# A change to a kernel

A Trainium2 kernel in raw Bass. Each change is traced through the code before it is run; then its result is given, and at the end why.

## The inputs

The reference program's inputs, by name, type and shape:

~~~text
x: float32 [2, 256, 256]
ctx_1024: float32 [2, 4096, 256]
mask_BxS2_bk0: bool [2, 4096]
mask_BxS2_ik0: int32 [2, 4096]
L0_xattn_Wq: float32 [256, 256]
L0_xattn_bq: float32 [256]
L0_xattn_Wk: float32 [256, 256]
L0_xattn_bk: float32 [256]
L0_xattn_Wv: float32 [256, 256]
L0_xattn_bv: float32 [256]
L0_xattn_Wo: float32 [256, 256]
L0_xattn_bo: float32 [256]
L0_attn_scale1: float32 [256]
L0_attn_scale2: float32 [256]
L0_attn_gamma: float32 [256]
L0_attn_qkv_w: float32 [768, 256]
L0_attn_proj_w: float32 [256, 256]
L0_attn_proj_b: float32 [256]
L0_attn_conv1_w: float32 [512, 256]
L0_attn_conv1_b: float32 [512]
L0_attn_conv2_w: float32 [256, 512]
L0_attn_conv2_b: float32 [256]
L0_ffn_w1_w: float32 [1024, 256]
L0_ffn_w1_s: float32 [1024]
L0_ffn_w2_w: float32 [1024, 256]
L0_ffn_w2_s: float32 [1024]
L0_ffn_h1_w: float32 [1024, 1024]
L0_ffn_h1_s: float32 [1024]
L0_ffn_h2_w: float32 [1024, 1024]
L0_ffn_h2_s: float32 [1024]
L0_ffn_w3_w: float32 [256, 1024]
L0_ffn_w3_s: float32 [256]
L1_xattn_Wq: float32 [256, 256]
L1_xattn_bq: float32 [256]
L1_xattn_Wk: float32 [256, 256]
L1_xattn_bk: float32 [256]
L1_xattn_Wv: float32 [256, 256]
L1_xattn_bv: float32 [256]
L1_attn_Wq: float32 [256, 256]
L1_attn_Wk: float32 [256, 256]
L1_attn_Wv: float32 [256, 256]
L1_attn_gamma: float32 [1]
L1_ffn_gate_w: float32 [8, 256]
L1_ffn_w_gate: float32 [8, 128, 256]
L1_ffn_w_up: float32 [8, 128, 256]
L1_ffn_w_down: float32 [8, 256, 128]
L2_xattn_Wq: float32 [256, 256]
L2_xattn_bq: float32 [256]
L2_xattn_Wk: float32 [256, 256]
L2_xattn_bk: float32 [256]
L2_xattn_Wv: float32 [256, 256]
L2_xattn_bv: float32 [256]
L2_attn_W_k: float32 [256, 256]
L2_attn_W_v: float32 [256, 256]
L2_attn_W_o: float32 [256, 256]
L2_ffn_router_w: float32 [256, 8]
L2_ffn_router_b: float32 [8]
L2_ffn_routed_w1: float32 [8, 256, 128]
L2_ffn_routed_w3: float32 [8, 256, 128]
L2_ffn_routed_w2: float32 [8, 128, 256]
L2_ffn_shared_w1: float32 [2, 256, 128]
L2_ffn_shared_w3: float32 [2, 256, 128]
L2_ffn_shared_w2: float32 [2, 128, 256]
L3_xattn_q_w: float32 [256, 256]
L3_xattn_q_b: float32 [256]
L3_xattn_k_w: float32 [256, 256]
L3_xattn_k_b: float32 [256]
L3_xattn_v_w: float32 [256, 256]
L3_xattn_v_b: float32 [256]
L3_attn_Wq: float32 [256, 256]
L3_attn_Wk: float32 [256, 256]
L3_attn_Wv: float32 [512, 256]
L3_attn_Wg: float32 [512, 256]
L3_attn_Wo: float32 [256, 512]
L3_attn_gnorm_w: float32 [128]
L3_ffn_wq: float32 [256, 256]
L3_ffn_bq: float32 [256]
L3_ffn_wk: float32 [256, 256]
L3_ffn_bk: float32 [256]
L3_ffn_wv: float32 [256, 256]
L3_ffn_bv: float32 [256]
L3_ffn_wo: float32 [256, 256]
L3_ffn_bo: float32 [256]
L3_ffn_ln1_g: float32 [256]
L3_ffn_ln1_b: float32 [256]
L3_ffn_ln2_g: float32 [256]
L3_ffn_ln2_b: float32 [256]
L3_ffn_wr: float32 [256, 8]
L3_ffn_w1: float32 [8, 256, 1024]
L3_ffn_b1: float32 [8, 1024]
L3_ffn_w2: float32 [8, 1024, 256]
L3_ffn_b2: float32 [8, 256]
~~~

## The kernel

This version passes the check below. Parts that the changes do not touch are left out, as marked.

~~~python
from contextlib import ExitStack
import numpy as np
import concourse.bass as bass
from concourse import mybir
ALU = mybir.AluOpType
ACT = mybir.ActivationFunctionType
F32 = mybir.dt.float32
BF16 = mybir.dt.bfloat16
U8 = mybir.dt.uint8
I32 = mybir.dt.int32
AX = mybir.AxisListType.X
T = 512
KEYS = 4096
BIG = float(2 ** 30)
PACK = {
    "c": [("ident", 128), ("triu", 128), ("iota8", 32), ("ones", 128)],
    "s0": [("Wq", 512), ("Wk", 512), ("Wv", 512), ("Wo", 512), ("bq", 2), ("bk", 2), ("bv", 2), ("bo", 256)],
    "s1": [("qkv", 1536), ("proj", 512), ("conv1", 1024), ("conv2", 1024), ("s1", 2), ("s2", 2),
           ("gamma", 256), ("pb", 256), ("c1b", 4), ("c2b", 256), ("bd16", 128)],
    "s2": [("w1", 2048), ("w2", 2048), ("w3", 2048), ("w1s", 8), ("w2s", 8), ("h1s", 8), ("h2s", 8), ("w3s", 256)],
    "s2h": [(f"h{i}", 1024) for i in range(16)],
    "s3": [("Wq", 512), ("Wk", 512), ("Wv", 512), ("bq", 2), ("bk", 2), ("bv", 256)],
# ... lines 23 to 35 left out
def places():
    at, where, span = 0, {}, {}
    for stage, entries in PACK.items():
        start = at
        for name, cols in entries:
            where[stage, name] = (at - start, cols)
            at += cols
        span[stage] = (start, at - start)
    return where, span, at
WHERE, SPAN, TOTAL = places()
class Queue:
    def __init__(self, sem):
        self.sem, self.ops, self.n, self.seen, self.pending = sem, [], 0, {}, []
    def __call__(self, fn, *deps):
        need = {}
        for s, v in flat(deps) + self.pending:
            if v > max(self.seen.get(s, 0), need.get(s, 0)):
                need[s] = v
        self.pending = []
        self.seen.update(need)
        self.n += 1
        self.ops.append((list(need.items()), fn))
        return (self.sem, self.n)
    def now(self):
        return (self.sem, self.n)
    def emit(self, eng):
        for waits, fn in self.ops:
            for s, v in waits:
                eng.wait_ge(s, v)
            fn().then_inc(self.sem, 1)
def flat(deps):
    out = []
    for d in deps:
        if d is None:
            continue
        if isinstance(d, list):
            out += flat(d)
        else:
            out.append(d)
    return out
class Ring:
    def __init__(self, slots):
        self.slots, self.free, self.i = slots, [None] * len(slots), 0
    def take(self):
        k = self.i % len(self.slots)
        self.i += 1
        return k, self.slots[k], self.free[k]
    def give(self, k, tok):
        self.free[k] = tok
def perceiver(nc, pack, x_in, ctx_n, ctx_t, mask0, mask1, out, only=(0, 99)):
    with ExitStack() as ctx:
        def sb(name, shape, dt=F32):
            return ctx.enter_context(nc.sbuf_tensor(name, shape, dt))
        PS = ctx.enter_context(nc.psum_tensor("PS", [128, 8, 512], F32))
        CT = sb("CT", [128, 2, 8192])
        CN = sb("CN", [128, 64, 256])
        X = sb("X", [128, 4, 256])
        H = sb("H", [128, 4, 256])
        HT = sb("HT", [128, 2, 512])
        CST = sb("CST", [128, SPAN["c"][1]])
        SM = sb("SM", [128, 1200])
        AR = sb("AR", [128, 15640])
        CNf = CN[:].rearrange("p a b -> p (a b)")
        CTf = CT[:].rearrange("p a b -> p (a b)")
        sems = {n: ctx.enter_context(nc.semaphore("s_" + n)) for n in ("pe", "dve", "act", "pool")}
        PE, DV, AC, PL = (Queue(sems[n]) for n in ("pe", "dve", "act", "pool"))
        V, A, G, TE = nc.vector, nc.scalar, nc.gpsimd, nc.tensor
        SP = []
        count = [0]
        def load(dst, src, *deps):
            count[0] += 1
            s = ctx.enter_context(nc.semaphore(f"d{count[0]}"))
            SP.append((flat(deps), dst, src, s))
            return (s, 16)
        sm_at = [0]
        def fence():
            sm_at[0] = 0
            now = [q.now() for q in (PE, DV, AC, PL) if q.n]
            for q in (PE, DV, AC, PL):
                q.pending = list(now)
            return now
        def sm(*shape):
            n = int(np.prod(shape))
            a = SM[:, sm_at[0]:sm_at[0] + n]
            sm_at[0] += n
            if len(shape) == 2:
                a = a.rearrange("p (a b) -> p a b", b=shape[1])
            if len(shape) == 3:
                a = a.rearrange("p (a b c) -> p a b c", b=shape[1], c=shape[2])
            return a
        def view(base, off, *shape):
            n = int(np.prod(shape))
            a = base[:, off:off + n]
            if len(shape) == 2:
                a = a.rearrange("p (a b) -> p a b", b=shape[1])
            if len(shape) == 3:
                a = a.rearrange("p (a b c) -> p a b c", b=shape[1], c=shape[2])
            if len(shape) == 4:
                a = a.rearrange("p (a b c d) -> p a b c d", b=shape[1], c=shape[2], d=shape[3])
            return a
        def weights(stage, base, off, *deps, shapes=()):
            start, n = SPAN[stage]
            tok = load(base[:, off:off + n], pack[:, start:start + n], *deps)
            got = {}
            for name, cols in PACK[stage]:
                o, c = WHERE[stage, name]
                got[name] = base[:, off + o:off + o + c]
            return got, tok
        def mat(a, kt):
            return a.rearrange("p (k o) -> p k o", k=kt)
        def tok(i):
            return slice(i * 128, i * 128 + 128)
        def mms(*jobs):
            def go():
                for o, l, r, a, z in jobs:
                    last = TE.matmul(o, l, r, start=a, stop=z, skip_group_check=True)
                return last
            return go
        def sum_jobs(o, pairs, first=True, final=True):
            n = len(pairs)
            return [(o, l, r, first and k == 0, final and k == n - 1) for k, (l, r) in enumerate(pairs)]
        cst, t_cst = weights("c", CST, 0)
        ident = cst["ident"]
        PB = Ring([0, 1, 2, 3, 4, 5])
        t_x = load(X[:], x_in.rearrange("b (i p) d -> p (b i) d", p=128))
        def bank():
            k, b, dep = PB.take()
            return k, PS[:, b, :], dep
        both = [0]
        def copy(o, i, *deps):
            both[0] ^= 1
            if both[0]:
                return DV(lambda: V.tensor_copy(o, i), *deps)
            return AC(lambda: A.copy(o, i), *deps)
        def to_T(src, dst, deps, post=None):
# ... lines 171 to 173 left out
                def go(i=i, ps=ps):
                    TE.transpose(ps[:, 0:128], src[:, i, 0:128], ident)
                    return TE.transpose(ps[:, 128:256], src[:, i, 128:256], ident)
# ... lines 177 to 186 left out
        def rsqrt(dst, src, scale, eps, *deps):
            t = DV(lambda: V.tensor_scalar(dst, src, scale, eps, ALU.mult, ALU.add), *deps)
            t = DV(lambda: V.reciprocal(dst, dst), t)
            return AC(lambda: A.activation(dst, dst, ACT.Sqrt), t)
        def norm_rows(src, dst, deps, eps=1e-5):
            st, mv, rs = sm(4, 6), sm(4, 2), sm(4)
            ts = []
            for i in range(4):
                t = DV(lambda i=i: V.bn_stats(st[:, i, :], src[:, i, :]), deps)
                ts.append(DV(lambda i=i: V.bn_aggr(mv[:, i, :], st[:, i, :]), t))
            t = rsqrt(rs, mv[:, :, 1], 1.0, eps, ts)
            return [DV(lambda i=i: V.tensor_scalar(dst[:, i, :], src[:, i, :], mv[:, i, 0:1], rs[:, i:i + 1],
                                                   ALU.subtract, ALU.mult), t) for i in range(4)]
        def rms_rows(src, dst, junk, deps):
            ss, rs = sm(4), sm(4)
            ts = [AC(lambda i=i: A.activation(junk[:, i, :], src[:, i, :], ACT.Square, accum_out=ss[:, i:i + 1]), deps)
                  for i in range(4)]
            t = rsqrt(rs, ss, 1.0, 0.0, ts)
            return [DV(lambda i=i: V.tensor_scalar(dst[:, i, :], src[:, i, :], rs[:, i:i + 1], None, ALU.mult),
                       t, ts[i]) for i in range(4)]
        def add_to_x(ps, i, n, t):
            v = X[:, i:i + n, :].rearrange("p a b -> p (a b)")
            return DV(lambda: V.tensor_tensor(v, ps, v, ALU.add), t)
        def add_row_x(row, *deps):
            return [PL(lambda i=i: G.tensor_tensor(X[:, i, :], X[:, i, :], row, ALU.add), *deps) for i in range(4)]
        def xattn(stage, W, t_w, scale, t_ct, t_cn, masks, last):
            hs = norm_rows(X, H, t_x_now[0])
            t_ht = to_T(H, HT, hs)
            Wq, Wk, Wv = (mat(W[k], 2) for k in ("Wq", "Wk", "Wv"))
            S = [view(AR, 4096 * k, KEYS) for k in range(2)]
            PTR = Ring([view(AR, 8192 + 512 * k, 512) for k in range(4)])
            QT, Q2 = view(AR, 8192, 2, 512), view(AR, 9216, 2, 512)
            OT, CX = HT, H[:].rearrange("p a b -> p (a b)").rearrange("p (k t) -> p k t", k=2)
# ... lines 220 to 236 left out
            for m in range(2):
# ... lines 238 to 241 left out
                t_q2.append(t)
            q_done = PE.now()
            t_s, s_free, mx, nb, rs, ri = {}, [None, masks[1] if masks else None], sm(4), sm(4), sm(4), sm(4)
            t_pt_first = q_done
            def scores(i):
                b = i // 2
                ts = []
                for c in range(8):
# ... lines 250 to 266 left out
                    ts.append(t)
                if masks and i == 1:
                    masks.append(masks_next(DV.now()))
                t = DV(lambda: V.tensor_reduce(mx[:, i:i + 1], S[i % 2], AX, ALU.max), ts)
                t = DV(lambda: V.tensor_scalar(nb[:, i:i + 1], mx[:, i:i + 1], -1.0, None, ALU.mult), t)
# ... lines 272 to 278 left out
            for i in range(4):
# ... lines 280 to 282 left out
                O = PS[:, 6 + i % 2, 0:256]
                def turn(c, i=i):
                    k, ps, free = bank()
                    def go():
                        for y in range(4):
                            u = c * 4 + y
                            l = TE.transpose(ps[:, y * 128:y * 128 + 128], S[i % 2][:, u * 128:u * 128 + 128], ident)
                        return l
                    t = PE(go, free, t_s[i])
                    kk, pt, pfree = PTR.take()
                    t = copy(pt, ps, t, pfree, t_pt_first)
                    PB.give(k, t)
                    return kk, pt, t
                nxt = [turn(0), turn(1)]
                for c in range(8):
# ... lines 298 to 300 left out
                    jobs = [(O, pt[:, y * 128:y * 128 + 128], CN[:, b * 32 + c * 4 + y, :],
                             c == 0 and y == 0, c == 7 and y == 3) for y in range(4)]
                    t = PE(mms(*jobs), t, t_cn[b * 2 + c // 4], o_free[i % 2])
                    PTR.give(kk, t)
# ... lines 305 to 329 left out
        QN = HT
        OB = H
        t_x_now = [t_x]
        W0, t_w0 = weights("s0", AR, 12288)
        MB = view(AR, 10240, 2048).bitcast(BF16)
        MW = [view(AR, 4096, 1024).bitcast(I32), view(AR, 14600, 1024).bitcast(I32)]
        MU = [w.bitcast(U8) for w in MW]
# ... lines 337 to 346 left out
        def bounds(b, *deps):
            return DV(lambda: V.tensor_scalar(MB, MU[b], 2 * BIG, -BIG, ALU.mult, ALU.add), t_mu[b], *deps)
# ... lines 349 to 352 left out
        if only[0] > 0:
            f = f + flat([t_x, t_w0, t_cst, t_mu, t_ct, t_cn])
            for q in (PE, DV, AC, PL):
                q.pending = list(f)
        def stage_1(f):
# ... lines 358 to 360 left out
            Y, Z = view(AR, o, 4, 256), view(AR, o + 1024, 4, 256)
            ZT = HT
            OT = view(AR, o + 2048, 2, 512)
            QF = view(AR, o + 3072, 2, 512)
            KV = view(AR, o + 4096, 4, 512)
            HD = view(AR, o + 6144, 4, 512)
            KM = view(AR, o + 6144, 2, 2, 128)
            KS = view(AR, o + 6656, 2, 2, 128)
            tmp = view(AR, o + 7168, 2, 512)
            qkv, proj, conv1, conv2 = mat(W["qkv"], 2), mat(W["proj"], 2), mat(W["conv1"], 2), mat(W["conv2"], 4)
            def scaled(col):
                def post(dst, ps, kt, t):
                    return DV(lambda: V.tensor_scalar(dst, ps, col[:, kt:kt + 1], 16.0 + 1e-6, ALU.mult, ALU.mult),
                              t, t_w)
                return post
# ... lines 376 to 449 left out
        def stage_2(f):
# ... lines 451 to 466 left out
            ring = Ring([view(AR, 8192 + 1024 * k, 8, 128) for k in range(4)])
            over = PE.now()
            src, dst = hA, hB
            for layer in range(2):
# ... lines 471 to 494 left out
        def stage_3(f):
            W, t_w = weights("s3", AR, 12288, f)
            t_x_now[0] = None
            xattn("s3", W, t_w, 1.0, t_ct, t_cn, [], None)
            return fence()
        if only[0] <= 3 <= only[1]:
            f = stage_3(f)
        def stage_4(f):
# ... lines 503 to 505 left out
            FT, GT = view(AR, 2048, 2, 512), view(AR, 3072, 2, 512)
            HV = view(AR, 4096, 4, 256)
            P, PT = view(AR, 5120, 4, 256), view(AR, 6144, 4, 256)
# ... lines 509 to 537 left out
                def go(i=i, ps=ps):
                    TE.transpose(ps[:, 0:128], P[:, i, 0:128], ident)
                    return TE.transpose(ps[:, 128:256], P[:, i, 128:256], ident)
# ... lines 541 to 555 left out
        def first_of_max(src, *deps):
            top, w, m, oh = sm(4), sm(4, 8), sm(4), sm(4, 8)
            up = lambda a: a.unsqueeze(2).to_broadcast([128, 4, 8])
            t = DV(lambda: V.tensor_reduce(top, src, AX, ALU.max), *deps)
            t = DV(lambda: V.tensor_tensor(w, src, up(top), ALU.is_equal), t)
            t = DV(lambda: V.tensor_tensor(w, w, cst["iota8"].rearrange("p (a b) -> p a b", b=8), ALU.mult), t)
            t = DV(lambda: V.tensor_reduce(m, w, AX, ALU.max), t)
            t = DV(lambda: V.tensor_tensor(oh, w, up(m), ALU.is_equal), t)
            return oh, top, t
# ... lines 565 to 578 left out
        def rows8(R, dst, *deps):
            k, ps, free = bank()
            def go():
                for i in range(4):
                    l = TE.transpose(ps[0:8, tok(i)], R[:, i, :], ident)
                return l
            t = PE(go, free, *deps)
            t = DV(lambda: V.tensor_copy(dst, ps[0:8, :]), t)
            PB.give(k, t)
            return t
        def up8(a):
            return a.unsqueeze(2).to_broadcast([128, 4, 8])
        def experts(W, n, n_gated, RT, t_rt, t_ht, work, gate_first):
# ... lines 592 to 597 left out
            def down(e, hk, h, t):
                wd = W[f"d{e}"]
                jobs = [(acc[i], h[:, tok(i)], wd, e == 0 and i % 2 == 0, e == n - 1) for i in range(4)]
                t = PE(mms(*jobs), t)
                h_r.give(hk, t)
                return t
# ... lines 604 to 643 left out
        def stage_5(f):
            W, t_w = weights("s5", AR, 0, f)
            t_ht = to_T(H, HT, norm_rows(X, H, None))
            lg, t = logits8(mat(W["gate"], 2), None, t_ht, t_w)
            oh, top, t = first_of_max(lg, t)
            rw, R = sm(4), sm(4, 8)
            t = AC(lambda: A.activation(rw, top, ACT.Sigmoid), t)
            t = DV(lambda: V.tensor_tensor(R, oh, up8(rw), ALU.mult), t)
            RT = AR[0:8, 8000:8512]
            t = rows8(R, RT, t)
            experts(W, 8, 8, RT, t, t_ht, 8600, True)
            return fence()
        if only[0] <= 5 <= only[1]:
            f = stage_5(f)
        def stage_6(f):
            W, t_w = weights("s6", AR, 12288, f)
            xattn("s6", W, t_w, 4.0, t_ct, t_cn, [], None)
            return fence()
        if only[0] <= 6 <= only[1]:
            f = stage_6(f)
        def heads_max(QA, kcols, nch, width, g, b, MX, NM, *deps):
# ... lines 665 to 677 left out
            for i in range(2):
                nm = NM[:, i, :].rearrange("p (j r) -> p j r", j=4)[:, :, 16]
                out_ts.append(DV(lambda i=i, nm=nm: V.tensor_reduce(nm, MX[:, i, :, 0:nch], AX, ALU.max), ts))
            last_mm = PE.now()
            for i in range(2):
                k, ps, free = bank()
# ... lines 684 to 689 left out
        def heads_mix(QA, krow, vrow, nkt, g, b, CTX, PTR, cb, *deps):
            C = PS[:, 6 + cb % 2, 0:256]
            pend = []
            def pv(kt, jj, kk, pt, t):
                jobs = []
                for y in range(2):
                    j = 2 * jj + y
                    h = 4 * g + j
                    jobs.append((C[32 * j:32 * j + 32, :], vrow(kt)[:, 17 * h:17 * h + 32], pt[:, y, :],
                                 kt == 0, kt == nkt - 1))
                t = PE(mms(*jobs), t, c_free[cb % 2])
                PTR.give(kk, t)
                return t
# ... lines 703 to 718 left out
            t = DV(lambda: V.tensor_copy(CTX[:, g, b * 256:b * 256 + 256], C), t)
            c_free[cb % 2] = t
            return t
        c_free = [None, None]
        pair_i = [0]
        def pair():
            k = pair_i[0] % 3
            pair_i[0] += 1
            return k, PS[:, 2 * k:2 * k + 2, :], [PB.free[2 * k], PB.free[2 * k + 1]]
        def give_pair(k, t):
            PB.free[2 * k] = PB.free[2 * k + 1] = t
        def heads_norm(CTX, RC, dsel, t_c):
            ts = []
            for g in range(4):
                k, ps, free = bank()
                t = PE(mms((ps, dsel, CTX[:, g, :], True, True)), free, t_c)
                t = DV(lambda g=g, ps=ps: V.reciprocal(RC[:, g % 2, :], ps), t)
                PB.give(k, t)
                ts.append(DV(lambda g=g: V.tensor_tensor(CTX[:, g, :], CTX[:, g, :], RC[:, g % 2, :], ALU.mult), t))
            return ts
        def values(W_, HTs, n, vrow, row, t_dep, t_ones):
            k, ps, free = bank()
            t = PE(mms(*sum_jobs(ps[:, 0:256], [(HTs[kt], W_[:, kt, :]) for kt in range(2)])), free, t_dep)
            o = vrow(n)[:, 0:272].rearrange("p (h r) -> p h r", r=17)[:, :, 0:16]
            p = ps[:, 0:256].rearrange("p (h r) -> p h r", r=16)
            if row is None:
                t = DV(lambda: V.tensor_copy(o, p), t, t_ones)
            else:
                t = DV(lambda: V.tensor_tensor(o, p, row.rearrange("p (h r) -> p h r", r=16), ALU.add), t, t_ones)
            PB.give(k, t)
            return t
        def stage_7(f):
            W, t_w = weights("s7", AR, 0, f)
            o = SPAN["s7"][1]
            KA, QA, CTX = view(AR, o, 4, 512), view(AR, o + 2048, 4, 512), view(AR, o + 4096, 4, 512)
            VP = view(AR, o + 6144, 4, 288)
            PTR = Ring([view(AR, o + 7296 + 512 * k, 2, 256) for k in range(3)])
            QP, SQ = view(AR, o + 8832, 512), view(AR, o + 9344, 512)
            BD = view(AR, o + 8832, 4, 128)
            RC = view(AR, o + 7296, 2, 512)
            Wkp, Wk, Wvp, Wo = mat(W["Wkp"], 2), mat(W["Wk"], 2), mat(W["Wvp"], 2), mat(W["Wo"], 4)
            t_ones = PL(lambda: G.memset(VP, 1.0))
            t_ht = to_T(H, HT, norm_rows(X, H, None))
            t_a = []
# ... lines 763 to 789 left out
            for b in range(2):
                for g in range(4):
                    t_c.append(heads_mix(QA, lambda kt, b=b, g=g: KA[:, g, tok(2 * b + kt)],
                                         lambda kt, b=b: VP[:, 2 * b + kt, :], 2, g, b, CTX, PTR, 4 * b + g, t_a, tv))
            t_n = heads_norm(CTX, RC, W["dsel"], [t_c, PE.now()])
            AO = QA
            ts = []
# ... lines 797 to 810 left out
        def stage_8(f):
# ... lines 812 to 819 left out
            t = DV(lambda: V.tensor_tensor(oh2, oh2, oh1, ALU.add), t)
            t2 = DV(lambda: V.tensor_tensor(ex, lg, up8(top), ALU.subtract), t)
            t2 = AC(lambda: A.activation(ex, ex, ACT.Exp), t2)
            t = DV(lambda: V.tensor_tensor(R, ex, oh2, ALU.mult), t2, t)
# ... lines 824 to 826 left out
            RT = AR[0:8, 9000:9512]
# ... lines 828 to 832 left out
        def stage_9(f):
            W, t_w = weights("s9", AR, 0, f)
            o = SPAN["s9"][1]
            ROWS = (0, 0, 0, 1, 1, 2)
            COLS = (0, 1, 2, 0, 1, 0)
            VP = view(CNf, 0, 32, 288)
            KSL = [view(CNf, 9216 + 2048 * k, 2048).bitcast(BF16) for k in range(3)]
            KSL.append(view(AR, o, 2048).bitcast(BF16))
            o += 2048
            QS = view(AR, o, 4096).bitcast(BF16).rearrange("p (h t) -> p h t", h=16)
            o += 4096
            QP = view(AR, o, 1536).bitcast(BF16).rearrange("p (s m t) -> p s m t", s=3, m=2)
            o += 1536
            PTR = Ring([view(AR, o + 1024 * k, 4, 256) for k in range(3)])
            KST = Ring([view(AR, o + 1536 * k, 1536).bitcast(BF16).rearrange("p (s t) -> p s t", s=3)
                        for k in range(2)])
            o += 3072
            RT = Ring([view(AR, o + 512 * k, 512) for k in range(2)])
            CXR = Ring([view(AR, o + 1024 + 256 * k, 256) for k in range(2)])
            o += 1536
            MM = view(AR, o, 256).bitcast(BF16).rearrange("p (a i r) -> p a i r", a=2, i=2)
            MI = view(AR, o + 256, 64).bitcast(I32)
            MB = view(AR, o + 320, 32).bitcast(BF16)
            IDB = view(AR, o + 352, 64).bitcast(BF16)
            assert o + 416 <= 15640
            Wq, Wk, Wv = mat(W["Wq"], 2), mat(W["Wk"], 2), mat(W["Wv"], 2)
            kd = nc.dram_tensor("k_parts", (3, 2, 256, KEYS), BF16, kind="Internal").ap()
            qd = nc.dram_tensor("q_parts", (3, 256, 512), BF16, kind="Internal").ap()
            md = nc.dram_tensor("mask_row", (2, KEYS), BF16, kind="Internal").ap()
            t_mi = load(MI.rearrange("p (b t) -> p b t", b=2), mask1.rearrange("b (p t) -> p b t", p=128), f)
            t_mb = DV(lambda: V.tensor_scalar(MB, MI, 0.0, -1e30, ALU.is_gt, ALU.mult), t_mi)
            t_md = load(md.rearrange("b (p t) -> p b t", p=128), MB.rearrange("p (b t) -> p b t", b=2), t_mb)
            t_idb = DV(lambda: V.tensor_copy(IDB, ident))
            t_init = [PL(lambda: G.memset(VP, 1.0)), DV(lambda: V.memset(MM, 0.0))]
            t_init.append(DV(lambda: V.memset(MM[:, :, :, 96], 1.0), t_init[1]))
            t_rows = [DV(lambda: V.memset(QS[96:99], 0.0))]
            t_rows.append(DV(lambda: V.memset(QS[96:97], 1.0), t_rows[0]))
            for ks in KSL:
                t_rows.append(DV(lambda ks=ks: V.memset(ks[96:99], -1.0)))
            def split(x, parts, bias, scale, t, *deps):
                rk, r, rf = RT.take()
                ta = DV(lambda: V.tensor_scalar(r, x, bias, scale, ALU.add, ALU.mult), t, rf)
                t1 = AC(lambda: A.copy(parts[0], r), ta, *deps)
                t2 = DV(lambda: V.tensor_tensor(r, r, parts[0], ALU.subtract), t1)
                t3 = AC(lambda: A.copy(parts[1], r), t2, *deps)
                t4 = PL(lambda: G.tensor_tensor(parts[2], r, parts[1], ALU.subtract), t3, *deps)
                RT.give(rk, t4)
                return ta, [t1, t3, t4]
            t_kd = {}
            for b in range(2):
                for m in range(2):
                    for c in range(4):
                        sk, st, sf = KST.take()
                        ts = []
                        for y in range(2):
                            s0 = b * KEYS + c * 1024 + y * 512
                            k, ps, free = bank()
                            t = PE(mms(*sum_jobs(ps, [(Wk[:, kt, tok(m)], CT[:, kt, s0:s0 + 512])
                                                      for kt in range(2)])), free, t_w)
                            ta, tt = split(ps, [st[:, s, y * 512:y * 512 + 512] for s in range(3)],
                                           W["bk"][:, m:m + 1], 1.0, t, sf)
                            PB.give(k, ta)
                            ts += tt
                        t = load(kd[:, b, m * 128:m * 128 + 128, c * 1024:c * 1024 + 1024].rearrange("s p t -> p s t"),
                                 st, ts)
                        KST.give(sk, t)
                        t_kd.setdefault((b, m), []).append(t)
            t_stage = KST.free
            hs = norm_rows(X, H, None)
            t_ht = to_T(H, HT, hs)
            tq = []
            for m in range(2):
                k, ps, free = bank()
                t = PE(mms(*sum_jobs(ps, [(Wq[:, kt, tok(m)], HT[:, kt, :]) for kt in range(2)])), free, t_ht)
                ta, tt = split(ps, [QP[:, s, m, :] for s in range(3)], W["bq"][:, m:m + 1], 0.25, t)
                PB.give(k, ta)
                tq += tt
            t = [load(qd[s].rearrange("(m p) t -> p m t", p=128), QP[:, s], tq) for s in range(3)]
            t_qs = [load(QS[16 * r:16 * r + 16], qd[s].rearrange("(h d) t -> d h t", d=16), t)
                    for r, s in enumerate(COLS)]
            def values_of(b, n, *deps):
                s0 = b * KEYS + n * 128
                return values(Wv, [CT[:, kt, s0:s0 + 128] for kt in range(2)], n, lambda n: VP[:, n, :], W["bv"],
                              list(deps), t_init)
            ksem = [ctx.enter_context(nc.semaphore(f"ks{k}")) for k in range(4)]
            kuse = [0, 0, 0, 0]
            t_ks = {}
            heads = [(b, h) for b in range(2) for h in range(16)]
            def fetch(n, *deps):
                b, h = heads[n]
                k = n % 4
                for r, s in enumerate(ROWS):
                    SP.append((flat([t_kd[b, h // 8], t_rows, list(deps)]), KSL[k][16 * r:16 * r + 16],
                               kd[s, b, 16 * h:16 * h + 16, :], ksem[k]))
                SP.append((flat([t_md, t_rows]), KSL[k][96:97], md[b:b + 1, :], ksem[k]))
                kuse[k] += 1
                t_ks[n] = (ksem[k], 16 * 7 * kuse[k])
            for n in range(4):
                fetch(n)
            t_v = [values_of(0, n) for n in range(32)]
            MX, mxs = sm(2, 2, 8), sm(2, 2)
            P1 = Ring([0, 1])
            P1.free = [PB.free[0], PB.free[1]]
            ST = Ring([2, 4])
            ST.free = [[PB.free[2], PB.free[3]], [PB.free[4], PB.free[5]]]
            CB = Ring([6, 7])
            t_red, t_aux, t_st = {}, {}, {}
            mm_free = [None, None]
            def best(n, u):
                b, h = heads[n]
                i, c = u // 8, u % 8
                k, bk, free = P1.take()
                ps = PS[:, bk, :]
                t = PE(mms((ps, QS[0:97, h, tok(2 * b + i)], KSL[n % 4][0:97, c * 512:c * 512 + 512], True, True)),
                       free, t_ks[n], t_qs, t_rows)
                t = DV(lambda: V.tensor_reduce(MX[:, n % 2, i, c:c + 1], ps, AX, ALU.max), t, t_red.get((n - 2, "all")))
                P1.give(k, t)
                t_red.setdefault(n, []).append(t)
            def best_rows(n):
                b, h = heads[n]
                a = n % 2
                m = mxs[:, a, :]
                t = DV(lambda: V.tensor_reduce(m, MX[:, a], AX, ALU.max), t_red[n])
                t_red[n, "all"] = t
                t = DV(lambda: V.tensor_copy(MM[:, a, :, 97], m), t, t_init, mm_free[a])
                t = DV(lambda: V.tensor_tensor(MM[:, a, :, 98], m, MM[:, a, :, 97], ALU.subtract), t)
                k, bk, free = P1.take()
                pb = PS[:, bk, 0:128].bitcast(BF16)
                def go():
                    TE.transpose(pb[:, 0:128], MM[:, a, 0, :], IDB)
                    return TE.transpose(pb[:, 128:256], MM[:, a, 1, :], IDB)
                t = PE(go, free, t, t_idb)
                mm_free[a] = t
                t = DV(lambda: V.tensor_copy(QS[96:99, h, b * 256:b * 256 + 256], pb[96:99, :]), t)
                P1.give(k, t)
                t_aux[n] = t
            def finish_head(n, cb, ck, t):
                b, h = heads[n]
                C = PS[:, cb, 0:256]
                xk, cx, xf = CXR.take()
                t = AC(lambda: A.copy(cx, C), t, xf)
                CB.give(ck, t)
                k, bk, free = P1.take()
                ps = PS[:, bk, 0:34].rearrange("p (i r) -> p i r", i=2)
                t = PE(mms(*[(ps[:, i, :], cx[:, tok(i)], W["sum17"], True, True) for i in range(2)]), free, t)
                CXR.give(xk, t)
                ri = sm(2)
                t = DV(lambda: V.reciprocal(ri, ps[:, :, 16]), t)
                for i in range(2):
                    x = X[:, 2 * b + i, 16 * h:16 * h + 16]
                    t = DV(lambda i=i, x=x: V.scalar_tensor_tensor(out=x, in0=ps[:, i, 0:16], scalar=ri[:, i:i + 1],
                                                                   in1=x, op0=ALU.mult, op1=ALU.add), t, hs)
                P1.give(k, t)
            for n in range(2):
                for u in range(16):
                    best(n, u)
            best_rows(0)
            pend = []
            late = None
            def mix(n, s, kk, pt, t, cb, ck, cf):
                h = heads[n][1]
                jobs = [(PS[32 * y:32 * y + 32, cb, 0:256], VP[:, 4 * s + y, 17 * h:17 * h + 32], pt[:, y, :],
                         s == 0, s == 7) for y in range(4)]
                t = PE(mms(*jobs), t, cf, t_v)
                PTR.give(kk, t)
                return t
            for n in range(32):
                b, h = heads[n]
                if n == 16:
                    while pend:
                        args = pend.pop(0)
                        t = mix(*args)
                        if args[1] == 7:
                            finish_head(args[0], args[5], args[6], t)
                    over = PE.now()
                    t_v = []
                    for m in range(32):
                        k, bk, free = P1.take()
                        ps = PS[:, bk, 0:256]
                        s0 = KEYS + m * 128
                        t = PE(mms(*sum_jobs(ps, [(CT[:, kt, s0:s0 + 128], Wv[:, kt, :]) for kt in range(2)])), free)
                        ov = VP[:, m, 0:272].rearrange("p (h r) -> p h r", r=17)[:, :, 0:16]
                        t = DV(lambda ov=ov, ps=ps: V.tensor_tensor(
                            ov, ps.rearrange("p (h r) -> p h r", r=16),
                            W["bv"].rearrange("p (h r) -> p h r", r=16), ALU.add), t, over)
                        P1.give(k, t)
                        t_v.append(t)
                ck, cb, cf = CB.take()
                for s in range(8):
                    k, bk, free = ST.take()
                    jobs = [(PS[:, bk + y // 2, (y % 2) * 256:(y % 2) * 256 + 256],
                             KSL[n % 4][0:99, (4 * s + y) * 128:(4 * s + y) * 128 + 128],
                             QS[0:99, h, b * 256:b * 256 + 256], True, True) for y in range(4)]
                    t = PE(mms(*jobs), free, t_aux[n])
                    st = t
                    kk, pt, pf = PTR.take()
                    t = AC(lambda bk=bk, pt=pt: A.activation(
                        pt, PS[:, bk:bk + 2, :].rearrange("p a (c q) -> p (a c) q", c=2), ACT.Exp), t, pf, t_stage)
                    ST.give(k, t)
                    pend.append((n, s, kk, pt, t, cb, ck, cf))
                    if n + 2 < 32:
                        best(n + 2, 2 * s)
                        best(n + 2, 2 * s + 1)
                    if s == 1 and n + 1 < 32:
                        best_rows(n + 1)
                    if late and s == 2:
                        finish_head(*late)
                        late = None
                    if len(pend) > 2:
                        args = pend.pop(0)
                        t = mix(*args)
                        if args[1] == 7:
                            late = (args[0], args[5], args[6], t)
                if n + 4 < 32:
                    fetch(n + 4, st)
            while pend:
                args = pend.pop(0)
                t = mix(*args)
                if args[1] == 7:
                    if late:
                        finish_head(*late)
                    late = (args[0], args[5], args[6], t)
            finish_head(*late)
            return fence()
        if only[0] <= 9 <= only[1]:
            f = stage_9(f)
        def stage_10(f):
            W, t_w = weights("s10", AR, 0, f)
            B0 = CNf
            RQ, RK = view(B0, 0, 2, 512), view(B0, 1024, 2, 512)
            VV, GG, OO = view(B0, 2048, 4, 512), view(B0, 4096, 4, 512), view(B0, 6144, 4, 512)
            AT = view(B0, 8192, 8, 512)
            OT = view(B0, 12288, 4, 512)
            tA, tB = view(B0, 14336, 512), view(B0, 14848, 512)
            t_ht = to_T(H, HT, norm_rows(X, H, None))
            cos = W["cos"].unsqueeze(1).to_broadcast([128, 2, 256])
            sin = W["sin"].unsqueeze(1).to_broadcast([128, 2, 256])
            ts, td = [], None
            for (a, s, dst, sc) in (("Wq", "Wqs", RQ, 0.125), ("Wk", "Wks", RK, 1.0)):
                wa, ws = mat(W[a], 2), mat(W[s], 2)
                for m in range(2):
                    k1, p1, f1 = bank()
                    k2, p2, f2 = bank()
                    t1 = PE(mms(*sum_jobs(p1, [(wa[:, kt, tok(m)], HT[:, kt, :]) for kt in range(2)])), f1, t_ht, t_w)
                    t2 = PE(mms(*sum_jobs(p2, [(ws[:, kt, tok(m)], HT[:, kt, :]) for kt in range(2)])), f2)
                    v2 = lambda p: p.rearrange("p (b t) -> p b t", b=2)
                    t1 = DV(lambda p=p1: V.tensor_tensor(v2(tA), v2(p), cos, ALU.mult), t1, td)
                    PB.give(k1, t1)
                    t2 = DV(lambda p=p2: V.tensor_tensor(v2(tB), v2(p), sin, ALU.mult), t2, td)
                    PB.give(k2, t2)
                    t = DV(lambda: V.tensor_tensor(tA, tA, tB, ALU.add), t1, t2)
                    td = DV(lambda m=m, dst=dst, sc=sc: V.tensor_scalar(dst[:, m, :], tA, sc, None, ALU.mult), t)
                    ts.append(td)
            tv, tg = [], []
            wv, wg = mat(W["Wv"], 2), mat(W["Wg"], 2)
            for i in range(4):
                k, ps, free = bank()
                t = PE(mms(*sum_jobs(ps, [(HT[:, kt, tok(i)], wv[:, kt, :]) for kt in range(2)])), free)
                t = AC(lambda i=i, ps=ps: A.copy(VV[:, i, :], ps), t)
# ... lines 1092 to 1115 left out
            for i in range(4):
# ... lines 1117 to 1125 left out
                PB.give(k, t)
                tq_before = AC.now()
                tq = []
                for h in range(4):
# ... lines 1130 to 1132 left out
                t2 = rsqrt(rr[:, i, :], ss[:, i, :], 1.0 / 128, 1e-5, tq)
                t3 = DV(lambda i=i: V.tensor_tensor(
                    GG[:, i, :].rearrange("p (h d) -> p h d", h=4), GG[:, i, :].rearrange("p (h d) -> p h d", h=4),
                    W["gn"].unsqueeze(1).to_broadcast([128, 4, 128]), ALU.mult), tg[i])
                for h in range(4):
                    t = DV(lambda i=i, h=h: V.scalar_tensor_tensor(
                        out=OO[:, i, tok(h)], in0=OO[:, i, tok(h)], scalar=rr[:, i, h:h + 1], in1=GG[:, i, tok(h)],
                        op0=ALU.mult, op1=ALU.mult), t2, t3, tq)
                k, ps, free = bank()
                def go(i=i, ps=ps):
                    for h in range(4):
                        z = TE.transpose(ps[:, tok(h)], OO[:, i, tok(h)], ident)
                    return z
# ... lines 1146 to 1158 left out
        def stage_11(f):
            ER = Ring([view(CTf, 4096 * k, 4096) for k in range(4)])
            expert_w = []
            def load_expert(e, *deps):
                s0 = SPAN["s11e"][0] + e * 4096
                kk, w, wf = ER.take()
                return kk, w, load(w, pack[:, s0:s0 + 4096], wf, *deps)
# ... lines 1166 to 1170 left out
            QA, KA, CTX = view(B0, 2048, 4, 512), view(B0, 4096, 4, 512), view(B0, 6144, 4, 512)
            VP = view(B0, 8192, 4, 288)
            PTR = Ring([view(B0, 9344 + 512 * k, 2, 256) for k in range(3)])
            RC = view(B0, 9344, 2, 512)
            MX, NM = view(B0, 10880, 2, 4, 8), view(B0, 10944, 2, 128)
            HH = [view(B0, 2048, 8, 512), view(AR, 7000, 8, 512)]
            ACC = view(B0, 11264, 4, 256)
            GT = B0[0:8, 12288:12800]
            M1, M2 = view(B0, 12800, 4, 8), view(B0, 12832, 4, 8)
            t_ones = [PL(lambda: G.memset(VP, 1.0)), PL(lambda: G.memset(NM, 0.0))]
            x1 = norm_rows(X, X1, None)
            def affine(g_, b_):
                def post(dst, ps, kt, t):
                    return DV(lambda: V.tensor_scalar(dst, ps, W[g_][:, kt:kt + 1], W[b_][:, kt:kt + 1],
                                                      ALU.mult, ALU.add), t, t_w)
                return post
# ... lines 1187 to 1200 left out
            for b in range(2):
                for g in range(4):
                    t_m = heads_max(QA, lambda c, b=b, g=g: KA[:, g, b * 256:b * 256 + 256], 1, 256, g, b, MX, NM,
                                    ts, t_ones, PE.now())
                    t_c.append(heads_mix(QA, lambda kt, b=b, g=g: KA[:, g, tok(2 * b + kt)],
                                         lambda kt, b=b: VP[:, 2 * b + kt, :], 2, g, b, CTX, PTR, 4 * b + g, t_m, tv))
            t_n = heads_norm(CTX, RC, W["dsel"], [t_c, PE.now()])
            wo = mat(W["Wo"], 4)
            x2 = []
            for i in range(4):
                t0 = PL(lambda i=i: G.tensor_tensor(X1[:, i, :], X1[:, i, :], W["bo"], ALU.add), x1, t_ht)
                k, ps, free = bank()
                t = PE(mms(*sum_jobs(ps[:, 0:256], [(CTX[:, g, tok(i)], wo[:, g, :]) for g in range(4)])), free, t_n)
# ... lines 1214 to 1219 left out
            t1 = DV(lambda: V.tensor_reduce(mxl, lg, AX, ALU.max), t)
            t1 = DV(lambda: V.tensor_tensor(pr, lg, up8(mxl), ALU.subtract), t1)
            t1 = AC(lambda: A.activation(pr, pr, ACT.Exp), t1)
            t1 = DV(lambda: V.tensor_reduce(den, pr, AX, ALU.add), t1)
# ... lines 1224 to 1253 left out
            GG = k2_
# ... lines 1255 to 1300 left out
        s_out = ctx.enter_context(nc.semaphore("s_out"))
        block = ctx.enter_context(nc.Block())
        @block.sync
        def _(eng):
            for deps, dst, src, s in SP:
                for ds, v in deps:
                    eng.wait_ge(ds, v)
                eng.dma_start(dst, src).then_inc(s, 16)
            for ds, v in f:
                eng.wait_ge(ds, v)
            eng.dma_start(out.rearrange("b (i p) d -> p (b i) d", p=128), X[:]).then_inc(s_out, 16)
            eng.wait_ge(s_out, 16)
        @block.tensor
        def _(eng):
            PE.emit(eng)
        @block.vector
        def _(eng):
            DV.emit(eng)
        @block.scalar
        def _(eng):
            AC.emit(eng)
        @block.gpsimd
        def _(eng):
            PL.emit(eng)
def _rows_to_partitions(w):
    w = np.asarray(w)
    k = w.shape[0] // 128
    return np.ascontiguousarray(w.reshape(k, 128, -1).transpose(1, 0, 2)).reshape(128, -1)
def _col(v):
    return np.ascontiguousarray(np.asarray(v).reshape(-1, 128).T)
def _row(v, times=1):
    v = np.tile(np.asarray(v), times)
    return np.broadcast_to(v[None, :], (128, v.size))
def _pad_out(w):
    w = np.asarray(w)
    o = np.zeros((w.shape[0], 16, 32), np.float32)
    o[:, :, :16] = w.reshape(w.shape[0], 16, 16)
    return o.reshape(w.shape[0], 512)
def _pad_in(w):
    w = np.asarray(w)
    o = np.zeros((16, 32, w.shape[1]), np.float32)
    o[:, :16] = w.reshape(16, 16, w.shape[1])
    return _rows_to_partitions(o.reshape(512, w.shape[1]))
def _pad_col(v, at, value):
    o = np.zeros((16, 32), np.float32)
    o[:, :16] = np.asarray(v).reshape(16, 16)
    o[:, at] = value
    return _col(o.reshape(512))
# ... lines 1349 to 1381 left out
def _pack(a):
    R = _rows_to_partitions
    c = _constants()
    g = {}
    def put(stage, **kw):
        for k, v in kw.items():
            g[stage, k] = v
    L = "L0_xattn_"
    put("s0", Wq=R(a[L + "Wq"]), Wk=R(a[L + "Wk"].T), Wv=R(a[L + "Wv"]), Wo=R(a[L + "Wo"]), bq=_col(a[L + "bq"]),
        bk=_col(a[L + "bk"]), bv=_col(a[L + "bv"]), bo=_row(a[L + "bo"]))
    L = "L0_attn_"
# ... lines 1393 to 1395 left out
    L = "L0_ffn_"
# ... lines 1397 to 1405 left out
    L = "L1_attn_"
    put("s4", Wq=R(a[L + "Wq"].T), Wk=R(a[L + "Wk"].T), Wv=R(a[L + "Wv"].T),
        gamma=np.broadcast_to(a[L + "gamma"].reshape(1, 1), (128, 1)))
    L = "L1_ffn_"
# ... lines 1410 to 1412 left out
    L = "L2_attn_"
    put("s7", Wkp=R(_pad_out(a[L + "W_k"].T)), Wk=R(a[L + "W_k"].T), Wvp=R(_pad_out(a[L + "W_v"].T)),
        Wo=_pad_in(a[L + "W_o"].T))
    L = "L2_ffn_"
# ... lines 1417 to 1420 left out
    L = "L3_xattn_"
    put("s9", Wq=R(a[L + "q_w"].T), Wk=R(a[L + "k_w"].T), Wv=R(a[L + "v_w"].T), bq=_col(a[L + "q_b"]),
        bk=_col(a[L + "k_b"]), bv=_row(a[L + "v_b"]))
    L = "L3_attn_"
    def swap(w):
        return np.ascontiguousarray(w.reshape(4, 2, 32, 256)[:, ::-1]).reshape(256, 256)
    put("s10", Wq=R(a[L + "Wq"].T), Wqs=R(swap(a[L + "Wq"]).T), Wk=R(a[L + "Wk"].T), Wks=R(swap(a[L + "Wk"]).T),
        Wv=R(a[L + "Wv"].T), Wg=R(a[L + "Wg"].T), Wo=R(a[L + "Wo"].T), gn=_row(a[L + "gnorm_w"]))
    L = "L3_ffn_"
# ... lines 1430 to 1446 left out
def build(nc, arrays, only=(0, 99)):
    args = [nc.dram_tensor(n, a.shape, mybir.dt.from_np(a.dtype), kind="ExternalInput").ap()
            for n, a in arrays.items()]
    out = nc.dram_tensor("out_dram", (2, 256, 256), F32, kind="ExternalOutput").ap()
    perceiver(nc, *args, out, only=only)
def lay_out(inputs):
    a = {k: np.asarray(v) for k, v in inputs.items()}
    ctxt = a["ctx_1024"].reshape(8192, 256)
    return {
        "pack": _pack(a),
        "x_in": np.ascontiguousarray(a["x"]),
        "ctx_n": np.ascontiguousarray(ctxt.reshape(64, 128, 256).transpose(1, 0, 2)),
        "ctx_t": np.ascontiguousarray(ctxt.reshape(8192, 2, 128).transpose(2, 1, 0)),
        "mask0": np.ascontiguousarray(a["mask_BxS2_bk0"]).view(np.int32),
        "mask1": np.ascontiguousarray(a["mask_BxS2_ik0"]),
    }
def kernel(**inputs):
    import concourse.bacc as _bacc
    from concourse.bass_utils import run_bass_kernel_spmd as _run
    nc = _bacc.Bacc("TRN2", target_bir_lowering=False, num_devices=1)
    arrays = lay_out(inputs)
    build(nc, arrays)
    r = _run(nc, [arrays], core_ids=[0])
    return r.results[0]["out_dram"]
~~~

## The check

Each version is built for the chip and then run in the instruction-level simulator with its race detector on. The run must end, and the outputs must be finite and agree with the reference within bounds. A version can fail by a data race, a semaphore race, a deadlock, NaN or inf, wrong values, a read of memory that it has not written, or a refusal by the build. The simulator fills memory that was never written with NaN and refuses most reads of bytes that still belong to an earlier tile. The race detector takes semaphore waits and drains, with what follows from them, as order. Queue order serves between TensorE's matmuls and transposes, except in the row-tile case below; on another engine it does not order a compute instruction's write after an earlier compute instruction's read, whatever the distance. It also counts as data races, when nothing orders them, two engines on one PSUM bank and 32-partition quadrant, reads included; two matmuls from different row tiles of one tiling mode into one bank and quadrant; and two Pool instructions in which different Q7 cores both read or both write the same 16 partitions, the cores being counted from each operand's start partition. A wait on an engine's compute instruction covers its earlier compute instructions. Most reads of SBUF or PSUM bytes last written under another tensor's name are refused, padding included.

## Change 1, to the kernel above

~~~diff
--- before.py
+++ after.py
@@ -867,15 +867,14 @@
             t_init.append(DV(lambda: V.memset(MM[:, :, :, 96], 1.0), t_init[1]))
             t_rows = [DV(lambda: V.memset(QS[96:99], 0.0))]
             t_rows.append(DV(lambda: V.memset(QS[96:97], 1.0), t_rows[0]))
-            for ks in KSL:
-                t_rows.append(DV(lambda ks=ks: V.memset(ks[96:99], -1.0)))
+            t_rows += [PL(lambda ks=ks: G.memset(ks[96:99], -1.0), PL.now()) for ks in KSL]
             def split(x, parts, bias, scale, t, *deps):
                 rk, r, rf = RT.take()
                 ta = DV(lambda: V.tensor_scalar(r, x, bias, scale, ALU.add, ALU.mult), t, rf)
                 t1 = AC(lambda: A.copy(parts[0], r), ta, *deps)
                 t2 = DV(lambda: V.tensor_tensor(r, r, parts[0], ALU.subtract), t1)
                 t3 = AC(lambda: A.copy(parts[1], r), t2, *deps)
-                t4 = PL(lambda: G.tensor_tensor(parts[2], r, parts[1], ALU.subtract), t3, *deps)
+                t4 = PL(lambda: G.tensor_tensor(parts[2], r, parts[1], ALU.subtract), t3, PL.now(), *deps)
                 RT.give(rk, t4)
                 return ta, [t1, t3, t4]
             t_kd = {}
@@ -937,7 +936,7 @@
             ST.free = [[PB.free[2], PB.free[3]], [PB.free[4], PB.free[5]]]
             CB = Ring([6, 7])
             t_red, t_aux, t_st = {}, {}, {}
-            mm_free = [None, None]
+            mm_free, t_mm = [None, None], [None, None]
             def best(n, u):
                 b, h = heads[n]
                 i, c = u // 8, u % 8
@@ -949,13 +948,16 @@
                 P1.give(k, t)
                 t_red.setdefault(n, []).append(t)
             def best_rows(n):
-                b, h = heads[n]
                 a = n % 2
                 m = mxs[:, a, :]
                 t = DV(lambda: V.tensor_reduce(m, MX[:, a], AX, ALU.max), t_red[n])
                 t_red[n, "all"] = t
                 t = DV(lambda: V.tensor_copy(MM[:, a, :, 97], m), t, t_init, mm_free[a])
-                t = DV(lambda: V.tensor_tensor(MM[:, a, :, 98], m, MM[:, a, :, 97], ALU.subtract), t)
+                t_mm[a] = DV(lambda: V.tensor_tensor(MM[:, a, :, 98], m, MM[:, a, :, 97], ALU.subtract), t)
+            def turn_rows(n):
+                b, h = heads[n]
+                a = n % 2
+                t = t_mm[a]
                 k, bk, free = P1.take()
                 pb = PS[:, bk, 0:128].bitcast(BF16)
                 def go():
@@ -966,12 +968,14 @@
                 t = DV(lambda: V.tensor_copy(QS[96:99, h, b * 256:b * 256 + 256], pb[96:99, :]), t)
                 P1.give(k, t)
                 t_aux[n] = t
-            def finish_head(n, cb, ck, t):
-                b, h = heads[n]
+            def close_head(n, cb, ck, t):
                 C = PS[:, cb, 0:256]
                 xk, cx, xf = CXR.take()
                 t = AC(lambda: A.copy(cx, C), t, xf)
                 CB.give(ck, t)
+                return n, xk, cx, t
+            def finish_head(n, xk, cx, t):
+                b, h = heads[n]
                 k, bk, free = P1.take()
                 ps = PS[:, bk, 0:34].rearrange("p (i r) -> p i r", i=2)
                 t = PE(mms(*[(ps[:, i, :], cx[:, tok(i)], W["sum17"], True, True) for i in range(2)]), free, t)
@@ -987,6 +991,7 @@
                 for u in range(16):
                     best(n, u)
             best_rows(0)
+            turn_rows(0)
             pend = []
             late = None
             def mix(n, s, kk, pt, t, cb, ck, cf):
@@ -1003,7 +1008,7 @@
                         args = pend.pop(0)
                         t = mix(*args)
                         if args[1] == 7:
-                            finish_head(args[0], args[5], args[6], t)
+                            finish_head(*close_head(args[0], args[5], args[6], t))
                     over = PE.now()
                     t_v = []
                     for m in range(32):
@@ -1033,16 +1038,18 @@
                     if n + 2 < 32:
                         best(n + 2, 2 * s)
                         best(n + 2, 2 * s + 1)
-                    if s == 1 and n + 1 < 32:
+                    if s == 0 and n + 1 < 32:
                         best_rows(n + 1)
-                    if late and s == 2:
+                    if s == 2 and n + 1 < 32:
+                        turn_rows(n + 1)
+                    if late and s == 4:
                         finish_head(*late)
                         late = None
                     if len(pend) > 2:
                         args = pend.pop(0)
                         t = mix(*args)
                         if args[1] == 7:
-                            late = (args[0], args[5], args[6], t)
+                            late = close_head(args[0], args[5], args[6], t)
                 if n + 4 < 32:
                     fetch(n + 4, st)
             while pend:
@@ -1051,7 +1058,7 @@
                 if args[1] == 7:
                     if late:
                         finish_head(*late)
-                    late = (args[0], args[5], args[6], t)
+                    late = close_head(args[0], args[5], args[6], t)
             finish_head(*late)
             return fence()
         if only[0] <= 9 <= only[1]:
~~~

### Trace

1. Hunks in order.
 - (a) The four `ks[96:99]` memsets move from DVE to Pool, each with `PL.now()`. They touch KSL[0..2] in CN, KSL[3] in AR, and `t_rows`.
 - (b) `t4` in `split` gains `PL.now()`.
 - (c) `t_mm` is added, two entries.
 - (d) `best_rows` is cut in two. `turn_rows` takes the P1 bank, the transposes, and the copy into QS[96:99].
 - (e) `finish_head` is cut. `close_head` takes the CXR slot, copies C, and gives back the CB bank.
 - (f) The prologue calls `turn_rows(0)`.
 - (g) The n == 16 flush nests the two calls.
 - (h) `best_rows` moves from s == 1 to s == 0, `turn_rows` sits at s == 2, and `finish_head` moves from s == 2 to s == 4. `late` holds the result of `close_head`, in the tail too.

2. Hunk (a), legality. The operand is a bf16 SBUF view on partitions 96 to 98, and no PSUM is involved. `ks=ks` binds each tile. `PL.now()` is evaluated before the enclosing `PL(...)` raises `n`, so it names the previous Pool instruction and never itself. A self-wait is therefore excluded.

3. Do these memsets collide with other Pool work? Counted from start partition 96, core 0 writes partitions 96 to 98, while the full-height `G.memset(VP, 1.0)` has core 6 on them. With VP's memset as number p, the four memsets are p+1 to p+4 and wait for p to p+3. `need` keeps each wait, because the value exceeds what `seen` holds. The Trainium skill states that consecutive Pool instructions are no barrier between Q7 cores and that a completion-semaphore wait is needed; that wait is present. The first `t4` is p+5 and carries `PL.now()` = p+4, so its core 6 is ordered after the core 0 writes. Later `t4`s each wait on their predecessor.

4. Are earlier users of these bytes finished? VP's memset is Pool's first instruction of the stage and consumes `q.pending`, the fence over all four engines. The ks memsets stand behind it and wait on it. VP covers CN floats 0 to 9215 and KSL[0] starts at 9216. KSL[3] starts at `SPAN["s9"][1]`, past the weight load. No overlap appears.

5. Who must come after the memsets? `fetch` writes rows 0 to 95 and then `KSL[k][96:97]` from `md`, with `t_rows` in both dependency lists. SP thus waits for Pool p+4 before replacing row 96. PE's `best` also carries `t_rows`, so the later `KSL[n % 4][0:99]` reads find rows 97 and 98 holding -1. The removed DVE memsets took only DVE tokens with them. The two QS memsets stay first in `t_rows`, so QS rows keep their order. The removed DVE tokens are not used elsewhere in the printed stage.

6. Hunk (d), are the values ready at s == 0? `best_rows(n+1)` reads all 16 entries of `t_red[n+1]`.
 - n = 0: `best(1, 0..15)` was issued in the prologue.
 - n = 7: `best(8, ·)` was issued during head 6, ending at s = 7 with u = 14 and 15.
 - n = 30: `best(31, ·)` was issued during head 29.
 At n = 31 the guard `n + 1 < 32` skips it. The maxima are complete each time.

7. Could MX be overwritten? In head n, `best(n+2, 0)` and `best(n+2, 1)` precede `best_rows(n+1)`, but they use parity n%2, the other half. They wait on `t_red[(n, "all")]`, set in head n-1 (the prologue for n = 0). Head n+1's `best(n+3, ·)` waits on `(n+1, "all")`, set at s = 0 of head n. The DVE write after the DVE read is held by a semaphore.

8. Could `mxs[:, a]` be rewritten while the old copy or subtract still reads it? For `best_rows(2)` in head 1, the readers were in `best_rows(0)`, in the prologue. Its reduce waits for `t_red[2]`, DVE tokens from head 0, later in the same queue. A wait on those covers the earlier readers. In the middle, `best_rows(8)` in head 7 waits on tokens of head 6, while the readers of `best_rows(6)` ran in head 5. Ordered.

9. MM: column 97 is written under `mm_free[a]`. For n+1 = 2 that is `turn_rows(0)`'s PE token, and for 8 it is `turn_rows(6)`'s, issued in head 5. Column 98 follows the copy through `t`. `turn_rows` reads `t_mm[a]` two steps after it was set, with no other call of that parity between. The token is the subtract, so both columns are covered. Columns 0 to 96 were covered by `t_init`, and IDB by `t_idb`.

10. QS: the copy into `QS[96:99, h, b * 256:...]` waits on the transposes, which PE issued after every `best(n+1, ·)` that reads row 96 there. `best(n+2, ·)`, now interleaved, reads another head's columns. Head n+1's scores wait for `t_aux[n+1]`, set at s = 2 of head n; head 0's is set by the prologue's `turn_rows(0)`. No key is missing.

11. P1 holds banks 0 and 1. Takers are `best`, `turn_rows`, `finish_head` and the n == 16 loop. Each takes, writes by PE, reads by DVE and gives within its own call, so no take happens with an outstanding slot. Each PE write waits for the bank's last DVE read. `best_rows` no longer takes a bank, hence none is held from s = 0 to s = 2. No bank is shared unordered.

12. `late`, by hand. After head n-1, `pend` holds s = 6 and 7. In head n, s = 0 pops 6, and s = 1 pops 7, whose mix feeds `close_head`. s = 2 and 3 find `late` set but not due, and s = 4 finishes it. No second `close_head` occurs meanwhile. At n = 16 `late` is None (head 14 finished at s = 4 of head 15), and the flush closes and finishes head 15. Head 16 restarts with `pend` empty, first popping at s = 2, and its s = 7 pops in head 17 at s = 1. After head 31 the tail pops 6 and 7, closes and finishes. Every head finishes once.

13. Signatures and rings. `close_head` returns `(n, xk, cx, t)`, matching `finish_head(n, xk, cx, t)`. The CXR slot taken at s = 1 is given at s = 4 before another take, and the reuse two heads later waits on the PE reader through `xf`. For CB, head n's bank is given in head n+1 at s = 1, before head n+2's `CB.take()`. Head 16 takes bank 6, head 15 having held 7. The ACT copy of C waits for the last mix, and PE meanwhile accumulates head n+1 in the other bank. `sm(2)` is called as often as before.

14. Can a cycle arise? Every token names an instruction appended earlier, and each engine emits in append order, SP included. `turn_rows` makes PE wait for DVE work appended at s = 0, whose own waits lie earlier. The waits are acyclic. Each wait names a counter raised only by one engine, in order.

15. The left-out lines (`to_T`, `_pack`, `_constants`, other stages) are not altered, and nothing above needs more than their printed use. No fault was found. The riskiest new access is the Pool memset at start partition 96 beside full-height Pool work. `PL.now()` in the memset list and in `t4` closes it, and `t_rows` in `fetch` closes the DMA side. The forecast is that the version passes.

Verdict before the run: it passes the check (chance of passing: 93 in 100).

### Result

The version passed the check.

## Why change 1 passed

A near version failed with a data race:

~~~text
RaceCondition: Serialization hazard (Pool instruction with Q7 core 0 writing SBUF partitions 96-111 then Pool instruction with Q7 core 6 writing SBUF partitions 96-111): the earlier instruction is Pool instruction #23 and engine Pool is only synchronized with Pool instructions through #22 when the current instruction issues; two Q7 cores both reading, or both writing, the same 16 SBUF partitions at the same time can corrupt data and hang the Pool engine (seen on trn2 hardware). Make the Pool engine wait for the earlier instruction's completion before it issues the current one.
Earlier instruction:
[cut]
~~~

From that version to this one:

~~~diff
--- before.py
+++ after.py
@@ -875,5 +875,5 @@
                 t2 = DV(lambda: V.tensor_tensor(r, r, parts[0], ALU.subtract), t1)
                 t3 = AC(lambda: A.copy(parts[1], r), t2, *deps)
-                t4 = PL(lambda: G.tensor_tensor(parts[2], r, parts[1], ALU.subtract), t3, *deps)
+                t4 = PL(lambda: G.tensor_tensor(parts[2], r, parts[1], ALU.subtract), t3, PL.now(), *deps)
                 RT.give(rk, t4)
                 return ta, [t1, t3, t4]
~~~

The easiest place to break was where the new Pool memsets at partition 96 meet full-height Pool work. In `G.memset(ks[96:99], -1.0)` the cores count from start partition 96, so core 0 writes there. The `t4` subtraction starts at partition 0, so core 6 writes partitions 96 to 111.

The near version's `t4` waited only on `t3`, an ACT token, and on `deps`. Pool's last self-wait was the one in the fourth `ks` memset, which reaches its predecessor. The message says exactly this: #23 is the earlier instruction, with synchronization only through #22. By the code, #23 is likely that fourth memset and the core 6 instruction likely the first `t4`. `PL.now()` in `t4` names #23 and closes the gap.

The `PL.now()` in the memset list orders the first memset after the full-height `G.memset(VP, 1.0)`; dropping it was not run. The rule on two cores writing the same 16 partitions comes from the check and the message. That Pool program order does not hold the cores together is in the Trainium skill's GPSIMD engine reference. Before the change, these rows were set by DVE, so in stage 9 Pool had no write that starts at partition 96.

The split head work holds as well: `t_mm[a]` carries the subtract to `turn_rows`, and `close_head` hands `xk, cx, t` to `finish_head`.

On a chip. No chip run of this version is shown, and a pass in the simulator leaves that open.

The trace in hindsight. The forecast was right. Step 3 decided it: with VP's memset as p, the fourth `ks` memset is p+4 and the first `t4` waits for p+4, which fits the message's #23.

Step 14 is false in "Each wait names a counter raised only by one engine, in order". `ksem[k]` is raised by seven DMAs per fetch, six from `ROWS` and one from `md`, whose completions have no such order. The wait is safe because it asks for the full sum, `16 * 7 * kuse[k]` (112, then 224), and `fetch(n + 4, st)` holds the next round behind PE's scores.

The pass settles for the checker the order of `best_rows`, `turn_rows` and `close_head`. No step rested on left-out lines.

To carry over. When a write on a few partitions with a nonzero start moves to Pool, count the Q7 cores from each operand's start partition, and check that the next full-height Pool instruction waits for that write, as well as that write for the one before it.
